# Layer-0 window pick through a three-way bf16 split of x, run-time choice between fast and slow paths, and an earlier base load for the window add

A Trainium2 kernel in raw Bass, reviewed for correctness before it was run.

## The reference

~~~python
import numpy as np
import jax
import jax.numpy as jnp
def _softmax(x, axis=-1):
    return jax.nn.softmax(x, axis=axis)
def _gelu(x):
    return jax.nn.gelu(x, approximate=True)
def _silu(x):
    return jax.nn.silu(x)
def _sigmoid(x):
    return jax.nn.sigmoid(x)
def _layernorm(x, axis=-1, eps=1e-05):
    m = jnp.mean(x, axis=axis, keepdims=True)
    v = jnp.var(x, axis=axis, keepdims=True)
    return (x - m) / jnp.sqrt(v + eps)
def _scatter_add(tgt, idx, src, axis=0):
    return tgt.at[idx].add(src)
def _segment_sum(src, seg, n):
    return jax.ops.segment_sum(src, seg, n)
kernel_name = 'mk_gnn_resnorm_d2_gnn_r8_06acff'
def setup_inputs(seed: int=0):
    np.random.seed(seed)
    _w = jnp.asarray
    def _rec_inputs():
        import jax
        import jax.numpy as jnp
        _gk = jax.random.key(seed)
        x = -0.0005121 + 1.001 * jax.random.normal(jax.random.fold_in(_gk, 1), (12500, 32), jnp.float32)
        src = jax.random.randint(jax.random.fold_in(_gk, 2), (200000,), 0, 12500, jnp.int32)
        dst = jnp.minimum((12500 * jax.random.uniform(jax.random.fold_in(_gk, 3), (200000,)) ** 2.0).astype(jnp.int32), 99999)
        _o = jnp.argsort(dst, stable=True)
        src = src[_o]
        dst = dst[_o]
        edge_attr_4 = 0.00109026 + 0.999989 * jax.random.normal(jax.random.fold_in(_gk, 12), (200000, 4), jnp.float32)
        edge_attr_8 = jax.random.uniform(jax.random.fold_in(_gk, 13), (200000, 8), jnp.float32, 0.0, 1)
        edge_weight = jax.random.uniform(jax.random.fold_in(_gk, 14), (200000,), jnp.float32, 0.0, 1)
        return (x, src, dst, edge_attr_4, edge_attr_8, edge_weight)
    x, src, dst, edge_attr_4, edge_attr_8, edge_weight = _rec_inputs()
    def _L0_gnn_setup():
        import jax, jax.numpy as jnp
        import numpy as np
        N_NODES = 12500
        N_EDGES = 200000
        D_FEAT = 32
        key = jax.random.key(seed)
        k1, k2, k3, k4 = jax.random.split(key, 4)
        features = jax.random.normal(k1, (N_NODES, D_FEAT), dtype=jnp.float32)
        row = jax.random.randint(k2, (N_EDGES,), 0, N_NODES, dtype=jnp.int32)
        col = jax.random.randint(k3, (N_EDGES,), 0, N_NODES, dtype=jnp.int32)
        edge_weight = jax.random.uniform(k4, (N_EDGES,), dtype=jnp.float32)
        return {'features': features, 'row': row, 'col': col, 'edge_weight': edge_weight}
    _L0_gnn_all = _L0_gnn_setup()
    _L0_gnn_in = {k: v for k, v in _L0_gnn_all.items() if k in ()}
    del _L0_gnn_all
    def _L1_gnn_setup():
        import jax, jax.numpy as jnp
        import numpy as np
        MUL = 8
        INV_SQRT3 = float(1.0 / np.sqrt(3.0))
        A_SCALAR = float(np.sqrt(1.0 / 128.0))
        A_VECTOR = float(np.sqrt(3.0 / 128.0))
        SQRT2 = float(np.sqrt(2.0))
        N_NODES, N_EDGES, NUM_BASIS, HIDDEN = (6250, 100000, 8, 256)
        WEIGHT_NUMEL = 4 * MUL * MUL
        k = jax.random.split(jax.random.key(seed), 7)
        node_features = jax.random.normal(k[0], (N_NODES, 4 * MUL), jnp.float32)
        edge_src = jax.random.randint(k[1], (N_EDGES,), 0, N_NODES)
        edge_dst = jax.random.randint(k[2], (N_EDGES,), 0, N_NODES)
        edge_sh = jax.random.normal(k[3], (N_EDGES, 4), jnp.float32)
        edge_scalars = jax.random.uniform(k[4], (N_EDGES, NUM_BASIS), jnp.float32)
        fc_w1 = jax.random.normal(k[5], (NUM_BASIS, HIDDEN), jnp.float32)
        fc_w2 = jax.random.normal(k[6], (HIDDEN, WEIGHT_NUMEL), jnp.float32)
        return dict(node_features=node_features, edge_src=edge_src, edge_dst=edge_dst, edge_sh=edge_sh, edge_scalars=edge_scalars, fc_w1=fc_w1, fc_w2=fc_w2)
    _L1_gnn_all = _L1_gnn_setup()
    _L1_gnn_in = {k: v for k, v in _L1_gnn_all.items() if k in ('fc_w1', 'fc_w2')}
    del _L1_gnn_all
    return {'x': x, 'src': src, 'dst': dst, 'edge_attr_4': edge_attr_4, 'edge_attr_8': edge_attr_8, 'edge_weight': edge_weight, 'L1_gnn_fc_w1': _L1_gnn_in['fc_w1'], 'L1_gnn_fc_w2': _L1_gnn_in['fc_w2']}
def reference(x, src, dst, edge_attr_4, edge_attr_8, edge_weight, L1_gnn_fc_w1, L1_gnn_fc_w2):
    import jax
    import jax.numpy as jnp
    def _L0_gnn_ref(features, row, col, edge_weight):
        import jax, jax.numpy as jnp
        import numpy as np
        N_NODES = 12500
        N_EDGES = 200000
        D_FEAT = 32
        gathered = features[col] * edge_weight[:, None]
        out = jax.ops.segment_sum(gathered, row, num_segments=N_NODES)
        return out
    def _L1_gnn_ref(node_features, edge_src, edge_dst, edge_sh, edge_scalars, fc_w1, fc_w2):
        import jax, jax.numpy as jnp
        import numpy as np
        MUL = 8
        INV_SQRT3 = float(1.0 / np.sqrt(3.0))
        A_SCALAR = float(np.sqrt(1.0 / 128.0))
        A_VECTOR = float(np.sqrt(3.0 / 128.0))
        SQRT2 = float(np.sqrt(2.0))
        N_NODES, N_EDGES, NUM_BASIS, HIDDEN = (6250, 100000, 8, 256)
        WEIGHT_NUMEL = 4 * MUL * MUL
        N = node_features.shape[0]
        E = edge_src.shape[0]
        h = jax.nn.relu(edge_scalars @ (fc_w1 * (1.0 / np.sqrt(NUM_BASIS)))) * SQRT2
        w = (h @ (fc_w2 * (1.0 / np.sqrt(HIDDEN)))).reshape(E, 4, MUL, MUL)
        x = node_features[edge_src]
        s1 = x[:, :MUL]
        v1 = x[:, MUL:].reshape(E, MUL, 3)
        s2 = edge_sh[:, 0]
        v2 = edge_sh[:, 1:4]
        out_s = A_SCALAR * (jnp.einsum('eu,euw->ew', s1 * s2[:, None], w[:, 0]) + INV_SQRT3 * jnp.einsum('eui,ei,euw->ew', v1, v2, w[:, 1]))
        out_v = A_VECTOR * INV_SQRT3 * (jnp.einsum('eu,euw,ei->ewi', s1, w[:, 2], v2) + jnp.einsum('eui,euw->ewi', v1 * s2[:, None, None], w[:, 3]))
        edge_features = jnp.concatenate([out_s, out_v.reshape(E, 3 * MUL)], axis=1)
        node_out = jax.ops.segment_sum(edge_features, edge_dst, num_segments=N)
        return node_out * (1.0 / np.sqrt(E / N))
    x = _layernorm(x + _L0_gnn_ref(x, src, dst, edge_weight), axis=-1)
    x = _layernorm(x + _L1_gnn_ref(x, src, dst, edge_attr_4, edge_attr_8, L1_gnn_fc_w1, L1_gnn_fc_w2), axis=-1)
    return x
_drawn_inputs = setup_inputs
def setup_inputs(seed=0):
    import zlib
    import numpy as np
    out = dict(_drawn_inputs(seed))
    spreads = {}
    factors = {}
    for name, (base, spread) in spreads.items():
        noise = np.random.default_rng([zlib.crc32(name.encode()), seed]).standard_normal(out[name].shape)
        drawn = base * np.exp(spread * noise) if base else spread * noise
        out[name] = jnp.asarray(drawn.astype(out[name].dtype))
    for name, factor in factors.items():
        out[name] = (out[name] * factor).astype(out[name].dtype)
    return out
~~~

## The kernel before

This version passed the check below.

Parts that the change does not touch are left out, as marked.

~~~python
from contextlib import ExitStack
import concourse.bass as bass
from concourse import mybir
F32 = mybir.dt.float32
BF16 = mybir.dt.bfloat16
I32 = mybir.dt.int32
ALU = mybir.AluOpType
ACT = mybir.ActivationFunctionType
AX_X = mybir.AxisListType.X
P = 128
N, E, D = 12500, 200000, 32
MUL, BASIS, HID = 8, 8, 256
T = 4
SB = P * T
U = 8
TURNS = -(-E // (SB * U))
NSB = TURNS * U
EP = NSB * SB
NJ = -(-N // P)
NP = P * NJ
ROWS = NP + P
WIN = P
SLOTS = 4
RING = 8
PRIME = 6
EPS = 1e-5
ESCOLS = 8 * EP // P
ESPART = ESCOLS // TURNS
NSPLIT = 3
KROWS = NSPLIT * NSPLIT * BASIS
CHUNK = 4
def after(s):
    return s + (1 + PRIME)
def spread(ap, axis, count):
    ap = ap.unsqueeze(axis)
    shape = list(ap.shape)
    shape[axis] = count
    return ap.to_broadcast(shape)
def gnn_kernel(nc, x, src, dst, first, weight, sh, es, w1, w2, out):
    tables = [nc.dram_tensor(f"table{t}", [ROWS, D], F32, kind="Internal").ap() for t in range(T)]
    nodes1 = nc.dram_tensor("nodes1", [NP, D], F32, kind="Internal").ap()
    es_split = nc.dram_tensor("es_split", [NSPLIT * BASIS, EP], BF16, kind="Internal").ap()
    ctx = ExitStack()
    with ctx:
        def sb(name, shape, dt=F32):
            return ctx.enter_context(nc.sbuf_tensor(name, shape, dt))
        def sem(name):
            return ctx.enter_context(nc.semaphore(name))
        src_i = sb("src_i", [P, NSB * T], I32)
        dst_i = sb("dst_i", [P, NSB * T], I32)
        first_i = sb("first_i", [P, NSB], I32)
        rel = sb("rel", [P, NSB * T])
        nrel = sb("nrel", [P, NSB * T])
        wgt = sb("wgt", [P, NSB * T])
        sh_sb = sb("sh_sb", [P, NSB * T * 4])
        big = sb("big", [P, ROWS])
        x1 = sb("x1", [P, NJ * D])
        work = sb("work", [P, NJ * D])
# ... lines 59 to 63 left out
        onescol = sb("onescol", [P, 1])
        zeros = sb("zeros", [P, ROWS // P * D // 3])
        trash = sb("trash", [P, 1])
        eps = sb("eps", [P, 1])
        ext = sb("ext", [P, 8])
        flag_i = sb("flag_i", [1, 1], I32)
        w1s = sb("w1s", [KROWS, 6, HID])
        w1p = sb("w1p", [KROWS, NSPLIT, HID], BF16)
        w1m = sb("w1m", [KROWS, NSPLIT])
        w1k = sb("w1k", [KROWS, HID], BF16)
        w2s = sb("w2s", [P, 2, HID])
        keyf = sb("keyf", [P, 2, T])
        oh_b = sb("oh_b", [P, 2, T, WIN], BF16)
        oht = sb("oht", [P, 2, T, P])
        oh = sb("oh", [P, 2, T, WIN])
        same = sb("same", [P, SLOTS, T, P])
        sq = sb("sq", [P, T, WIN])
        junk = sb("junk", [P, T, P])
        dup = sb("dup", [P, 2, 3, T])
        xwin = sb("xwin", [P, SLOTS, D])
        msg = sb("msg", [P, 2, T, D])
        comb = sb("comb", [P, RING, T, D])
        sidx = sb("sidx", [P, RING, T], I32)
        gidx = sb("gidx", [P, SLOTS, T], I32)
        gat = sb("gat", [P, SLOTS, T, D])
        hs = sb("hs", [KROWS, 2, CHUNK * SB], BF16)
        hT = sb("hT", [P, 2, 2, SB])
        vv = sb("vv", [P, T, MUL, 3])
        vdot = sb("vdot", [P, T, MUL])
        prod_s = sb("prod_s", [P, T, MUL, 2 * MUL])
        prod_v = sb("prod_v", [P, T, 4, MUL, MUL])
        red = sb("red", [P, T, 9, MUL])
        es_sb = sb("es_sb", [P, 2 * ESPART])
        es_b = [sb(f"es_b{m}", [P, ESPART], BF16) for m in range(NSPLIT)]
        ps_w = ctx.enter_context(nc.psum_tensor("ps_w", [P, 4, 512], F32))
        ps_h = ctx.enter_context(nc.psum_tensor("ps_h", [P, 2, 512], F32))
        ps_d = ctx.enter_context(nc.psum_tensor("ps_d", [P, 512], F32))
        ps_a = ctx.enter_context(nc.psum_tensor("ps_a", [P, 512], F32))
        es_f = es_sb[:, 0:ESPART]
        es_r = es_sb[:, ESPART:2 * ESPART]
        iota_ps = ps_d[:, 0:P]
        oht_ps = ps_w[:, 0, 0:SB // 2].bitcast(BF16).rearrange("p (t e) -> p t e", t=T)
        x_ps = ps_w[:, 1, 0:T * D].rearrange("p (t f) -> p t f", t=T)
        key_ps0 = ps_w[:, 2, :].rearrange("p (t e) -> p t e", t=T)
        comb_ps0 = ps_w[:, 3, 0:T * D].rearrange("p (t f) -> p t f", t=T)
        key_ps1 = ps_a[:, :].rearrange("p (t e) -> p t e", t=T)
        comb_ps1 = ps_a[:, 0:T * D].rearrange("p (t f) -> p t f", t=T)
        s_edges, s_w, s_sh, s_wload, s_init = map(sem, ("s_edges", "s_w", "s_sh", "s_wload", "s_init"))
        s_const, s_iotab, s_zero, s_step, s_flag, s_flagps = map(
            sem, ("s_const", "s_iotab", "s_zero", "s_step", "s_flag", "s_flagps"))
        s_nrel, s_esdone = sem("s_nrel"), sem("s_esdone")
        s_w1k, s_w2, s_link, s_ext = sem("s_w1k"), sem("s_w2"), sem("s_link"), sem("s_ext")
        s_es, s_esa, s_esb, s_esr, s_esc, s_esout = map(
            sem, ("s_es", "s_esa", "s_esb", "s_esr", "s_esc", "s_esout"))
        s_tab = sem("s_tab")
        s_x1out, s_out = sem("s_x1out"), sem("s_out")
        s_turned, s_turned_read = sem("s_turned"), sem("s_turned_read")
        s_landed = [sem(f"s_landed{n}") for n in range(2)]
        s_centred = [sem(f"s_centred{n}") for n in range(2)]
        s_squared = [sem(f"s_squared{n}") for n in range(2)]
        s_summed = [sem(f"s_summed{n}") for n in range(2)]
        s_std = [sem(f"s_std{n}") for n in range(2)]
        s_normed = [sem(f"s_normed{n}") for n in range(2)]
        def layer_sems(n):
            return {name: sem(f"{name}{n}") for name in (
                "keyf", "oh", "oht_ps", "oht", "key_ps", "same", "key_free", "sidx", "x_ps",
                "msg", "comb_ps", "comb", "retired", "gidx", "hps0", "hps1", "ht0", "ht1",
                "w_ps", "w_free", "pre", "dot", "ps", "pv", "rs", "rv", "scaled",
                "cross", "outer", "sq", "asked", "acc", "added")}
        L = [layer_sems(0), layer_sems(1)]
        s_xwin = [sem(f"s_xwin{q}") for q in range(SLOTS)]
        s_gat = [[sem(f"s_gat{n}_{q}") for q in range(SLOTS)] for n in range(2)]
        s_scat = [[sem(f"s_scat{n}_{t}") for t in range(T)] for n in range(2)]
        s_hs = [sem(f"s_hs{b}") for b in range(2)]
        block = ctx.enter_context(nc.Block())
        def sweep(eng, step, head=0):
            for i in range(head):
                for k in range(U):
                    step(i * U + k, k, i, lambda d: True)
            with eng.Fori(head, TURNS - 1) as i:
                for k in range(U):
                    step(i * U + k, k, i, lambda d: True)
            for k in range(U):
                step((TURNS - 1) * U + k, k, TURNS - 1, lambda d: k + d < U)
        def uses(i, k):
            return i * (U // SLOTS) + k // SLOTS
        def both(eng, program):
            eng.wait_ge(s_flag, 1)
            flag = eng.value_load(flag_i[0:1, 0:1], min_val=0, max_val=1)
            program(False)
        @block.sync
        def _(eng):
            eng.dma_start(dst_i[:, :], dst).then_inc(s_edges, 16)
            eng.dma_start(first_i[:, :], first).then_inc(s_edges, 16)
            eng.dma_start(src_i[:, :], src).then_inc(s_edges, 16)
            eng.dma_start(wgt[:, :], weight).then_inc(s_w, 16)
            for q in range(NSPLIT * NSPLIT):
                eng.dma_start(w1s[q * BASIS:(q + 1) * BASIS, 0, :], w1).then_inc(s_wload, 16)
            eng.dma_start(w2s[:, :, :], w2.rearrange("(c p) n -> p c n", c=2)).then_inc(s_wload, 16)
            eng.dma_start(sh_sb[:, :], sh).then_inc(s_sh, 16)
            eng.dma_start(tables[0].rearrange("(p r) f -> p (r f)", p=P),
                          x.rearrange("(p r) f -> p (r f)", p=P)).then_inc(s_init, 16)
            eng.wait_ge(s_zero, 1)
            for t in range(1, T):
                eng.dma_start(tables[t].rearrange("(p a r) f -> p a (r f)", p=P, a=3),
                                      spread(zeros[:, :], 1, 3)).then_inc(s_init, 16)
            es_out = es_split.rearrange("(m r) (c n) -> m (r c) n", m=NSPLIT, c=P // BASIS)
            es_in = es.rearrange("r (c n) -> (r c) n", c=P // BASIS)
            def split_io(k, i):
                if k == 0:
                    eng.wait_ge(s_esdone, i * 2 + 1)
                    eng.dma_start(es_f, es_in[:, bass.ds(i * ESPART, ESPART)]).then_inc(s_es, 16)
                if k == U - 1:
                    eng.wait_ge(s_esc, i + 1)
                    eng.sem_inc(s_esdone, 1)
                    for m in range(NSPLIT):
                        eng.dma_start(es_out[m, :, bass.ds(i * ESPART, ESPART)], es_b[m][:, :]).then_inc(s_esout, 16)
                    eng.wait_ge(s_esout, i * (16 * NSPLIT) + 16 * NSPLIT)
                    eng.sem_inc(s_esdone, 1)
            def load_tables():
                for t in range(T):
                    eng.dma_start(big[:, t * NJ * D:(t + 1) * NJ * D],
                                  tables[t][0:NP, :].rearrange("(p r) f -> p (r f)", p=P)).then_inc(s_tab, 16)
            def program(fast):
                def window(s, k, i, more):
                    if fast:
                        base = eng.value_load(first_i[0:1, bass.ds(s, 1)], min_val=0, max_val=N - 1)
                        eng.wait_ge(L[0]["x_ps"], after(s - SLOTS))
                        eng.dma_start(xwin[:, k % SLOTS, :], x[bass.ds(base, WIN), :]).then_inc(s_xwin[k % SLOTS], 16)
                    split_io(k, i)
                eng.wait_ge(s_edges, 48)
                eng.sem_inc(s_esdone, 1)
                sweep(eng, window)
                eng.wait_ge(s_landed[0], 1)
                load_tables()
                eng.wait_ge(s_normed[0], 1)
                eng.dma_start(nodes1.rearrange("(p r) f -> p (r f)", p=P), x1[:, :]).then_inc(s_x1out, 16)
                if not fast:
                    eng.wait_ge(s_tab, 16 * T)
                    for t in range(T):
                        eng.dma_start(tables[t].rearrange("(p a r) f -> p a (r f)", p=P, a=3),
                                      spread(zeros[:, :], 1, 3)).then_inc(s_init, 16)
                def scalars(s, k, i, more):
                    if k % CHUNK:
                        return
                    eng.wait_ge(L[1]["hps1"], after(s - CHUNK - 1))
                    b = k // CHUNK
                    for m in range(NSPLIT):
                        eng.dma_start(hs[m * NSPLIT * BASIS:(m + 1) * NSPLIT * BASIS, b, :],
                                      es_split[:, bass.ds(s * SB, CHUNK * SB)]).then_inc(s_hs[b], 16)
                sweep(eng, scalars)
                if not fast:
                    eng.wait_ge(s_landed[1], 1)
                    load_tables()
# ... lines 218 to 223 left out
        def _(eng):
            nc.gpsimd.memset(zeros[:, :], 0.0).then_inc(s_zero, 1)
            nc.gpsimd.iota(iota_sb[:, :], pattern=[[1, P]], base=0, channel_multiplier=0,
                           allow_small_or_imprecise_dtypes=True).then_inc(s_const, 1)
            nc.gpsimd.iota(trash[:, :], pattern=[[0, 1]], base=NP, channel_multiplier=1,
                           allow_small_or_imprecise_dtypes=True).then_inc(s_const, 1)
            nc.gpsimd.memset(eps[:, :], EPS).then_inc(s_const, 1)
            nc.gpsimd.memset(onescol[:, :], 1.0).then_inc(s_const, 1)
# ... lines 232 to 236 left out
            nc.gpsimd.affine_select(out=tri[:, :], in_=tri[:, :], compare_op=ALU.is_gt, fill=0.0,
                                    base=0, pattern=[[-1, P]], channel_multiplier=1).then_inc(s_const, 1)
            for m in (ident, identb):
                nc.gpsimd.affine_select(out=m[:, :], in_=m[:, :], compare_op=ALU.not_equal, fill=1.0,
                                        base=0, pattern=[[-1, P]], channel_multiplier=1).then_inc(s_const, 1)
            nc.gpsimd.affine_select(out=w1m[:, :], in_=w1m[:, :], compare_op=ALU.is_ge, fill=0.0,
                                    base=0, pattern=[[-NSPLIT * BASIS, NSPLIT]],
# ... lines 244 to 248 left out
            def gather(n, s, k, i, table):
                q = k % SLOTS
                eng.wait_ge(L[n]["gidx"], after(s))
                eng.wait_ge(L[n]["msg" if n == 0 else "pv"], after(s - SLOTS))
                eng.sem_inc(L[n]["asked"], 1)
                for t in range(T):
# ... lines 255 to 260 left out
            def scatter(n, s, k, head):
# ... lines 262 to 264 left out
                for t in range(T):
# ... lines 266 to 273 left out
                    ).then_inc(s_scat[n][t], 16)
            def program(fast):
                eng.sem_inc(L[0]["retired"], (RING - 1) * T)
                if fast:
# ... lines 278 to 286 left out
                for t in range(T):
                    eng.wait_ge(s_scat[0][t], NSB * 16)
                eng.sem_inc(s_landed[0], 1)
                eng.wait_ge(s_x1out, 16)
                if fast:
                    sweep(eng, lambda s, k, i, more: gather(1, s, k, i, nodes1))
                else:
                    eng.sem_inc(L[1]["retired"], (RING - 1) * T)
                    for k in range(2):
                        gather(1, k, k, 0, nodes1)
                    def step(s, k, i, more):
                        if more(2):
                            gather(1, s + 2, k + 2, i, nodes1)
                        scatter(1, s, k, first_one(s))
                    sweep(eng, step, head=1)
                    for t in range(T):
                        eng.wait_ge(s_scat[1][t], NSB * 16)
                    eng.sem_inc(s_landed[1], 1)
            both(eng, program)
        @block.scalar
        def _(eng):
            eng.wait_ge(s_const, 13)
            nc.scalar.activation(iota_ps, iota_sb[:, :], ACT.Copy).then_inc(s_iotab, 1)
            def split(k, i):
                if k == 1:
                    eng.wait_ge(s_es, i * 16 + 16)
                    nc.scalar.activation(es_b[0][:, :], es_f, ACT.Copy).then_inc(s_esa, 1)
                if k == 3:
                    eng.wait_ge(s_esr, i + 1)
                    nc.scalar.activation(es_b[1][:, :], es_r, ACT.Copy).then_inc(s_esb, 1)
            def index(n, s, k, i, ids):
                eng.wait_ge(L[n]["msg" if n == 0 else "pv"], after(s - SLOTS))
                nc.scalar.activation(gidx[:, k % SLOTS, :], ids[:, bass.ds(s * T, T)], ACT.Copy)\
                    .then_inc(L[n]["gidx"], 1)
            def one_hot_out(s, k):
                eng.wait_ge(L[0]["oht_ps"], after(s))
                eng.wait_ge(L[0]["x_ps"], after(s - 2))
                nc.scalar.activation(oht[:, k % 2, :, :], oht_ps, ACT.Copy).then_inc(L[0]["oht"], 1)
            def comb_out(n, s, k):
                eng.wait_ge(L[n]["comb_ps"], after(s))
                eng.wait_ge(L[n]["retired"], s * T + T)
                nc.scalar.activation(comb[:, k % RING, :, :], comb_ps0 if n == 0 else comb_ps1, ACT.Copy)\
                    .then_inc(L[n]["comb"], 1)
            def hidden(s, k):
# ... lines 331 to 334 left out
            def one_hot(s, k):
                eng.wait_ge(L[1]["oh"], after(s - 1))
                for t in range(T):
                    last = nc.scalar.activation(sq[:, t, :], iota_sb[:, :], ACT.Square,
                                                bias=nrel[:, bass.ds(s * T + t, 1)])
                last.then_inc(L[1]["sq"], 1)
                eng.wait_ge(L[1]["sq"], after(s))
                eng.wait_ge(L[1]["acc"], after(s - 2))
                nc.scalar.activation(oh[:, k % 2, :, :], sq[:, :, :], ACT.Relu, scale=-1.0, bias=onescol[:, :])\
                    .then_inc(L[1]["oh"], 1)
            def norm(n):
                eng.wait_ge(s_centred[n], 1)
                nc.scalar.activation(big[:, 0:NJ * D], work[:, :], ACT.Square).then_inc(s_squared[n], 1)
                eng.wait_ge(s_summed[n], 1)
                nc.scalar.activation(stat[:, 2, :], stat[:, 1, :], ACT.Sqrt, bias=eps[:, :],
                                     scale=1.0 / D).then_inc(s_std[n], 1)
            def program(fast):
                eng.sem_inc(L[0]["comb"], PRIME)
                eng.sem_inc(L[0]["oht"], PRIME)
# ... lines 354 to 394 left out
        def _(eng):
            eng.wait_ge(s_const, 13)
            eng.wait_ge(s_step, 4)
            nc.tensor.matmul(ps_a[0:1, 0:1], ext[:, 4:5], onescol[:, :], start=True, stop=True).then_inc(s_flagps, 1)
            def one_hot_turn(s, k):
                eng.wait_ge(L[0]["oh"], after(s))
                eng.wait_ge(L[0]["oht"], after(s - 1))
                for t in range(T):
                    last = nc.tensor.transpose(oht_ps[:, t, :], oh_b[:, k % 2, t, :], identb[:, :])
                last.then_inc(L[0]["oht_ps"], 1)
            def keys(n, s, k):
                eng.wait_ge(L[n]["keyf"], after(s))
                eng.wait_ge(L[n]["key_free"], after(s - 1))
                if n == 1:
                    eng.wait_ge(L[1]["comb"], after(s - 1))
                for t in range(T):
                    last = nc.tensor.transpose((key_ps0 if n == 0 else key_ps1)[:, t, :],
                                               keyf[:, k % 2, t:t + 1].to_broadcast([P, P]), ident[:, :])
                last.then_inc(L[n]["key_ps"], 1)
            def pick(s, k, i):
                eng.wait_ge(L[0]["oht"], after(s))
                eng.wait_ge(s_xwin[k % SLOTS], uses(i, k) * 16 + 16)
                eng.wait_ge(L[0]["msg"], after(s - 1))
                for t in range(T):
                    last = nc.tensor.matmul(x_ps[:, t, :], oht[:, k % 2, t, :], xwin[:, k % SLOTS, :],
                                            start=True, stop=True)
                last.then_inc(L[0]["x_ps"], 1)
            def combine(n, s, k):
                eng.wait_ge(L[n]["msg"], after(s))
                eng.wait_ge(L[n]["same"], after(s))
                eng.wait_ge(L[n]["comb"], after(s - 1))
                if n == 1:
                    eng.wait_ge(L[1]["key_free"], after(s))
                for t in range(T):
                    last = nc.tensor.matmul((comb_ps0 if n == 0 else comb_ps1)[:, t, :],
                                            same[:, k % SLOTS, t, :], msg[:, k % 2, t, :], start=True, stop=True)
                last.then_inc(L[n]["comb_ps"], 1)
            def hidden(s, k, i):
                b = k // CHUNK % 2
                if k % CHUNK == 0:
                    eng.wait_ge(s_hs[b], (i + k // U) * (16 * NSPLIT) + 16 * NSPLIT)
                for c in range(2):
                    eng.wait_ge(L[1][f"ht{c}"], after(s - 1))
                    nc.tensor.matmul(ps_h[:, c, :], w1k[:, c * P:(c + 1) * P],
                                     hs[:, b, k % CHUNK * SB:(k % CHUNK + 1) * SB], start=True, stop=True)\
                        .then_inc(L[1][f"hps{c}"], 1)
            def weights(s, k):
# ... lines 442 to 444 left out
                for t in range(T):
                    at = 2 * (k % 2) + t // 2
                    for c in range(2):
                        last = nc.tensor.matmul(ps_w[:, at, t % 2 * HID:(t % 2 + 1) * HID],
                                                hT[:, k % 2, c, t * P:(t + 1) * P], w2s[:, c, :],
                                                start=(c == 0), stop=(c == 1))
                last.then_inc(L[1]["w_ps"], 1)
            def window_sum(s, k):
                eng.wait_ge(L[1]["msg"], after(s))
                eng.wait_ge(L[1]["oh"], after(s))
                eng.wait_ge(L[1]["added"], after(s - 1))
                for t in range(T):
                    last = nc.tensor.matmul(ps_a[0:D, 0:WIN], msg[:, k % 2, t, :], oh[:, k % 2, t, :],
                                            start=(t == 0), stop=(t == T - 1))
                last.then_inc(L[1]["acc"], 1)
            def program(fast):
                for name in ("oht_ps", "key_ps", "x_ps", "comb_ps"):
                    eng.sem_inc(L[0][name], PRIME)
# ... lines 463 to 496 left out
                if fast:
                    eng.wait_ge(L[1]["added"], after(NSB - 1))
                    eng.wait_ge(L[1]["pv"], after(NSB - 1))
                    acc_v = big[0:D, 0:NP].rearrange("f (p j) -> f j p", j=NJ)
                    for j in range(NJ):
# ... lines 502 to 505 left out
                        if j % 16 == 15 or j == NJ - 1:
                            last.then_inc(s_turned, 1)
            both(eng, program)
        @block.vector
        def _(eng):
            V = nc.vector
            eng.wait_ge(s_edges, 48)
            rel_v = rel[:, :].rearrange("p (s t) -> p s t", t=T)
            V.tensor_tensor(rel_v, dst_i[:, :].rearrange("p (s t) -> p s t", t=T),
                            spread(first_i[:, :], 2, T), ALU.subtract).then_inc(s_step, 1)
            eng.wait_ge(s_step, 1)
            V.tensor_scalar(nrel[:, :], rel[:, :], -1.0, None, ALU.mult).then_inc(s_nrel, 1)
            V.tensor_reduce(ext[:, 0:1], rel[:, :], AX_X, ALU.max).then_inc(s_step, 1)
            V.tensor_reduce(ext[:, 1:2], rel[:, :], AX_X, ALU.min).then_inc(s_step, 1)
            eng.wait_ge(s_step, 3)
            V.tensor_scalar(ext[:, 2:3], ext[:, 0:1], WIN - 0.5, None, ALU.is_gt).then_inc(s_ext, 1)
            V.tensor_scalar(ext[:, 3:4], ext[:, 1:2], -0.5, None, ALU.is_lt).then_inc(s_ext, 1)
            eng.wait_ge(s_ext, 2)
            V.tensor_tensor(ext[:, 4:5], ext[:, 2:3], ext[:, 3:4], ALU.add).then_inc(s_step, 1)
            eng.wait_ge(s_flagps, 1)
            V.tensor_scalar(flag_i[:, :], ps_a[0:1, 0:1], 0.5, None, ALU.is_gt).then_inc(s_flag, 1)
            eng.wait_ge(s_wload, 16 * 10)
            eng.wait_ge(s_const, 13)
            w = lambda j: w1s[:, j, :]
            chain = [0]
            def link(ins):
                chain[0] += 1
                ins.then_inc(s_link, 1)
                eng.wait_ge(s_link, chain[0])
            link(V.tensor_copy(w1p[:, 0, :], w(0)))
            link(V.tensor_tensor(w(1), w(0), w1p[:, 0, :], ALU.subtract))
            link(V.tensor_copy(w1p[:, 1, :], w(1)))
            link(V.tensor_tensor(w(2), w(1), w1p[:, 1, :], ALU.subtract))
            link(V.tensor_copy(w1p[:, 2, :], w(2)))
            link(V.tensor_scalar(w(3), w1p[:, 0, :], w1m[:, 0:1], None, ALU.mult))
            link(V.scalar_tensor_tensor(w(4), w1p[:, 1, :], w1m[:, 1:2], w(3), ALU.mult, ALU.add))
            V.scalar_tensor_tensor(w1k[:, :], w1p[:, 2, :], w1m[:, 2:3], w(4), ALU.mult, ALU.add)\
                .then_inc(s_w1k, 1)
            scale = (1.0 / HID ** 0.5) * (1.0 / 128.0) ** 0.5 / (E / N) ** 0.5
            link(V.tensor_scalar(w2s[:, :, :], w2s[:, :, :], scale, None, ALU.mult))
            V.tensor_scalar(w2s[:, :, 2 * MUL * MUL:3 * MUL * MUL], w2s[:, :, 2 * MUL * MUL:3 * MUL * MUL],
                            1.0 / 3.0 ** 0.5, None, ALU.mult).then_inc(s_w2, 1)
            def split(k, i):
                if k == 2:
                    eng.wait_ge(s_esa, i + 1)
                    V.tensor_tensor(es_r, es_f, es_b[0][:, :], ALU.subtract).then_inc(s_esr, 1)
                if k == 4:
                    eng.wait_ge(s_esb, i + 1)
                    V.tensor_tensor(es_b[2][:, :], es_r, es_b[1][:, :], ALU.subtract).then_inc(s_esc, 1)
            def key_cast(n, s, k, ids):
                eng.wait_ge(L[n]["sidx"], after(s - 2))
                V.tensor_copy(keyf[:, k % 2, :], ids[:, bass.ds(s * T, T)]).then_inc(L[n]["keyf"], 1)
            def one_hot(s, k):
                eng.wait_ge(L[0]["oht_ps"], after(s - 2))
# ... lines 560 to 562 left out
            def dedupe(n, s, k):
# ... lines 564 to 566 left out
                eng.wait_ge(L[n]["key_ps"], after(s))
                eng.wait_ge(L[n]["comb"], after(s - SLOTS))
                V.tensor_tensor(same[:, k % SLOTS, :, :], key_ps, spread(keyf[:, b, :], 2, P), ALU.is_equal)\
                    .then_inc(L[n]["same"], 1)
                for t in range(T):
                    last = V.scalar_tensor_tensor(junk[:, t, :], key_ps[:, t, :], keyf[:, b, t:t + 1], tri[:, :],
                                                  ALU.is_equal, ALU.mult, accum_out=dup[:, b, 0, t:t + 1])
                last.then_inc(L[n]["key_free"], 1)
                V.tensor_scalar(dup[:, b, 1, :], keyf[:, b, :], -1.0, trash[:, :], ALU.mult, ALU.add)\
                    .then_inc(L[n]["scaled"], 1)
# ... lines 577 to 584 left out
            def message(s, k, i, fast):
                eng.wait_ge(L[0]["comb"], after(s - 2))
                if fast:
                    eng.wait_ge(L[0]["x_ps"], after(s))
                    rows = x_ps
                else:
                    eng.wait_ge(s_gat[0][k % SLOTS], uses(i, k) * 16 * T + 16 * T)
                    rows = gat[:, k % SLOTS, :, :]
                V.tensor_tensor(msg[:, k % 2, :, :], rows, spread(wgt[:, bass.ds(s * T, T)], 2, D), ALU.mult)\
# ... lines 594 to 601 left out
            def tensor_product(s, k, between):
# ... lines 603 to 608 left out
                eng.wait_ge(L[1]["pre"], after(s))
                V.tensor_reduce(vdot[:, :, :], vv[:, :, :, :], AX_X, ALU.add).then_inc(L[1]["dot"], 1)
                vec = gat[:, q, :, MUL:D].rearrange("p t (u i) -> p t u i", i=3)
                for c in range(3):
                    V.tensor_tensor(prod_v[:, :, c, :, :],
                                    wv[:, :, 3 * m2:4 * m2].rearrange("p t (u w) -> p t u w", u=MUL),
                                    spread(vec[:, :, :, c], 3, MUL), ALU.mult)
                eng.wait_ge(L[1]["dot"], after(s))
                V.tensor_tensor(prod_v[:, :, 3, :, :], wv[:, :, 2 * m2:3 * m2].rearrange("p t (u w) -> p t u w", u=MUL),
                                spread(vdot[:, :, :], 3, MUL), ALU.mult).then_inc(L[1]["pv"], 1)
                eng.wait_ge(L[1]["ps"], after(s))
                V.tensor_reduce(red[:, :, 0:2, :].rearrange("p t c w -> p t (c w)"),
                                prod_s[:, :, :, :].rearrange("p t u n -> p t n u"), AX_X, ALU.add)\
                    .then_inc(L[1]["rs"], 1)
                eng.wait_ge(L[1]["pv"], after(s))
                V.tensor_reduce(red[:, :, 2:6, :], prod_v[:, :, :, :, :].rearrange("p t c u w -> p (t c) w u"),
                                AX_X, ALU.add).then_inc(L[1]["rv"], 1)
                eng.wait_ge(L[1]["rs"], after(s))
                V.tensor_tensor(red[:, :, 6:9, :], spread(red[:, :, 0, :], 2, 3),
                                spread(sh_at(s)[:, :, 1:4], 3, MUL), ALU.mult).then_inc(L[1]["cross"], 1)
                eng.wait_ge(L[1]["rv"], after(s))
                V.tensor_tensor(red[:, :, 1:5, :].rearrange("p t c w -> p t (c w)"),
                                red[:, :, 1:5, :].rearrange("p t c w -> p t (c w)"),
                                spread(sh_at(s)[:, :, 0], 2, 4 * MUL), ALU.mult).then_inc(L[1]["outer"], 1)
                between()
                eng.wait_ge(L[1]["cross"], after(s))
                eng.wait_ge(L[1]["outer"], after(s))
                V.tensor_tensor(msg[:, k % 2, :, :], red[:, :, 1:5, :].rearrange("p t c w -> p t (c w)"),
                                red[:, :, 5:9, :].rearrange("p t c w -> p t (c w)"), ALU.add)\
                    .then_inc(L[1]["msg"], 1)
            def add_window(s, k):
                base = eng.value_load(first_i[0:1, bass.ds(s, 1)], min_val=0, max_val=N - 1)
                eng.wait_ge(L[1]["acc"], after(s))
                eng.wait_ge(L[1]["added"], after(s - 1))
                V.tensor_tensor(big[0:D, bass.ds(base, WIN)], ps_a[0:D, 0:WIN], big[0:D, bass.ds(base, WIN)],
                                ALU.add).then_inc(L[1]["added"], 1)
            def table_sum():
                for t in range(1, T):
                    V.tensor_tensor(work[:, :], big[:, 0:NJ * D] if t == 1 else work[:, :],
                                    big[:, t * NJ * D:(t + 1) * NJ * D], ALU.add).then_inc(s_link, 1)
                    chain[0] += 1
                    eng.wait_ge(s_link, chain[0])
            def norm(n, dest):
                zv = work[:, :].rearrange("p (j f) -> p j f", f=D)
                link(V.tensor_reduce(stat[:, 0, :], zv, AX_X, ALU.add))
                link(V.tensor_scalar(stat[:, 3, :], stat[:, 0, :], -1.0 / D, None, ALU.mult))
                V.tensor_tensor(zv, zv, spread(stat[:, 3, :], 2, D), ALU.add).then_inc(s_centred[n], 1)
                eng.wait_ge(s_squared[n], 1)
                V.tensor_reduce(stat[:, 1, :], big[:, 0:NJ * D].rearrange("p (j f) -> p j f", f=D),
                                AX_X, ALU.add).then_inc(s_summed[n], 1)
                eng.wait_ge(s_std[n], 1)
                link(V.reciprocal(stat[:, 3, :], stat[:, 2, :]))
                V.tensor_tensor(dest[:, :].rearrange("p (j f) -> p j f", f=D), zv,
                                spread(stat[:, 3, :], 2, D), ALU.mult).then_inc(s_normed[n], 1)
            def program(fast):
# ... lines 664 to 689 left out
                eng.wait_ge(s_tab, 16 * T)
                table_sum()
                norm(0, x1)
                if fast:
                    link(V.memset(big[0:D, :], 0.0))
                eng.wait_ge(s_sh, 16)
                def step1(s, k, i, more, head=False):
                    if not fast:
                        key_cast(1, s, k, dst_i)
                        dedupe(1, s, k)
                    pre(s, k, i)
                    first_s = isinstance(s, int) and s == 0
                    tensor_product(s, k, lambda: fast and not first_s and add_window(s - 1, k))
                sweep(eng, step1, head=1)
                if fast:
                    add_window(NSB - 1, U - 1)
                if fast:
                    for g in range(-(-NJ // 16)):
                        eng.wait_ge(s_turned, g + 1)
                        j0, j1 = 16 * g, min(NJ, 16 * g + 16)
                        part = ps_w[:, g % 4, 0:(j1 - j0) * D].rearrange("p (j f) -> p j f", f=D)
                        last = add_nodes(j0, j1, part)
                        last.then_inc(s_turned_read, 1)
                    eng.wait_ge(s_turned_read, -(-NJ // 16))
                else:
                    eng.wait_ge(s_tab, 32 * T)
                    table_sum()
                    link(V.tensor_copy(big[:, 0:NJ * D], work[:, :]))
                    link(add_nodes(0, NJ, big[:, 0:NJ * D].rearrange("p (j f) -> p j f", f=D)))
                norm(1, work)
                chain[0] = saved
            def add_nodes(j0, j1, part):
                xv = x1[:, j0 * D:j1 * D].rearrange("p (j f) -> p j f", f=D)
                wv = work[:, j0 * D:j1 * D].rearrange("p (j f) -> p j f", f=D)
                V.tensor_tensor(wv[:, :, 0:MUL], xv[:, :, 0:MUL], part[:, :, 0:MUL], ALU.add)
                return V.tensor_tensor(wv[:, :, MUL:D].rearrange("p j (w i) -> p j w i", i=3),
                                       xv[:, :, MUL:D].rearrange("p j (w i) -> p j w i", i=3),
                                       part[:, :, MUL:D].rearrange("p j (i w) -> p j w i", i=3), ALU.add)
            both(eng, program)
def kernel(x, src, dst, edge_attr_4, edge_attr_8, edge_weight, L1_gnn_fc_w1, L1_gnn_fc_w2):
# ... lines 730 to 753 left out
    args = [nc.dram_tensor(name, a.shape, mybir.dt.from_np(a.dtype), kind="ExternalInput").ap()
            for name, a in arrays.items()]
    out = nc.dram_tensor("out", (NP, D), F32, kind="ExternalOutput").ap()
# ... lines 757 to 760 left out
~~~

## The change

The layer-0 pick on TensorE becomes three bf16 matmuls per tile instead of one fp32 matmul. At the start, x is split into three bf16 parts whose sum is x; the parts are stored interleaved per row in `x_split`, and each window load brings all three. The kernel branches on the flag again, so inputs whose destinations fit the 128-row windows take the fast path and others the general one. In layer 1, `add_window` loads its base register ahead of the instructions that precede the add, so the register load overlaps other work.

~~~diff
--- before.py
+++ after.py
@@ -38,8 +38,9 @@
     return ap.to_broadcast(shape)
 def gnn_kernel(nc, x, src, dst, first, weight, sh, es, w1, w2, out):
     tables = [nc.dram_tensor(f"table{t}", [ROWS, D], F32, kind="Internal").ap() for t in range(T)]
     nodes1 = nc.dram_tensor("nodes1", [NP, D], F32, kind="Internal").ap()
+    x_split = nc.dram_tensor("x_split", [ROWS, NSPLIT * D], BF16, kind="Internal").ap()
     es_split = nc.dram_tensor("es_split", [NSPLIT * BASIS, EP], BF16, kind="Internal").ap()
     ctx = ExitStack()
     with ctx:
         def sb(name, shape, dt=F32):
@@ -73,15 +74,15 @@
         w1k = sb("w1k", [KROWS, HID], BF16)
         w2s = sb("w2s", [P, 2, HID])
         keyf = sb("keyf", [P, 2, T])
         oh_b = sb("oh_b", [P, 2, T, WIN], BF16)
-        oht = sb("oht", [P, 2, T, P])
+        oht = sb("oht", [P, 2, T, P], BF16)
         oh = sb("oh", [P, 2, T, WIN])
         same = sb("same", [P, SLOTS, T, P])
         sq = sb("sq", [P, T, WIN])
         junk = sb("junk", [P, T, P])
         dup = sb("dup", [P, 2, 3, T])
-        xwin = sb("xwin", [P, SLOTS, D])
+        xwin = sb("xwin", [P, SLOTS, NSPLIT * D], BF16)
         msg = sb("msg", [P, 2, T, D])
         comb = sb("comb", [P, RING, T, D])
         sidx = sb("sidx", [P, RING, T], I32)
         gidx = sb("gidx", [P, SLOTS, T], I32)
@@ -98,8 +99,12 @@
         ps_w = ctx.enter_context(nc.psum_tensor("ps_w", [P, 4, 512], F32))
         ps_h = ctx.enter_context(nc.psum_tensor("ps_h", [P, 2, 512], F32))
         ps_d = ctx.enter_context(nc.psum_tensor("ps_d", [P, 512], F32))
         ps_a = ctx.enter_context(nc.psum_tensor("ps_a", [P, 512], F32))
+        XC = ROWS // P * D
+        x_f, x_r = big[:, 0:XC], big[:, XC:2 * XC]
+        x_parts = big[:, 2 * XC:2 * XC + NSPLIT * XC // 2].bitcast(BF16)
+        x_b = x_parts.rearrange("p (r m f) -> p m r f", m=NSPLIT, f=D)
         es_f = es_sb[:, 0:ESPART]
         es_r = es_sb[:, ESPART:2 * ESPART]
         iota_ps = ps_d[:, 0:P]
         oht_ps = ps_w[:, 0, 0:SB // 2].bitcast(BF16).rearrange("p (t e) -> p t e", t=T)
@@ -110,8 +115,10 @@
         comb_ps1 = ps_a[:, 0:T * D].rearrange("p (t f) -> p t f", t=T)
         s_edges, s_w, s_sh, s_wload, s_init = map(sem, ("s_edges", "s_w", "s_sh", "s_wload", "s_init"))
         s_const, s_iotab, s_zero, s_step, s_flag, s_flagps = map(
             sem, ("s_const", "s_iotab", "s_zero", "s_step", "s_flag", "s_flagps"))
+        s_xin, s_xa, s_xr, s_xb, s_xc, s_xsplit = map(
+            sem, ("s_xin", "s_xa", "s_xr", "s_xb", "s_xc", "s_xsplit"))
         s_nrel, s_esdone = sem("s_nrel"), sem("s_esdone")
         s_w1k, s_w2, s_link, s_ext = sem("s_w1k"), sem("s_w2"), sem("s_link"), sem("s_ext")
         s_es, s_esa, s_esb, s_esr, s_esc, s_esout = map(
             sem, ("s_es", "s_esa", "s_esb", "s_esr", "s_esc", "s_esout"))
@@ -149,11 +156,15 @@
             return i * (U // SLOTS) + k // SLOTS
         def both(eng, program):
             eng.wait_ge(s_flag, 1)
             flag = eng.value_load(flag_i[0:1, 0:1], min_val=0, max_val=1)
-            program(False)
+            with eng.If(flag == 0):
+                program(True)
+            with eng.Else():
+                program(False)
         @block.sync
         def _(eng):
+            eng.dma_start(x_f, x.rearrange("(p r) f -> p (r f)", p=P)).then_inc(s_xin, 16)
             eng.dma_start(dst_i[:, :], dst).then_inc(s_edges, 16)
             eng.dma_start(first_i[:, :], first).then_inc(s_edges, 16)
             eng.dma_start(src_i[:, :], src).then_inc(s_edges, 16)
             eng.dma_start(wgt[:, :], weight).then_inc(s_w, 16)
@@ -188,11 +199,14 @@
                 def window(s, k, i, more):
                     if fast:
                         base = eng.value_load(first_i[0:1, bass.ds(s, 1)], min_val=0, max_val=N - 1)
                         eng.wait_ge(L[0]["x_ps"], after(s - SLOTS))
-                        eng.dma_start(xwin[:, k % SLOTS, :], x[bass.ds(base, WIN), :]).then_inc(s_xwin[k % SLOTS], 16)
+                        eng.dma_start(xwin[:, k % SLOTS, :], x_split[bass.ds(base, WIN), :]).then_inc(s_xwin[k % SLOTS], 16)
                     split_io(k, i)
+                eng.wait_ge(s_xc, 1)
+                eng.dma_start(x_split.rearrange("(p r) f -> p (r f)", p=P), x_parts).then_inc(s_xsplit, 16)
                 eng.wait_ge(s_edges, 48)
+                eng.wait_ge(s_xsplit, 16)
                 eng.sem_inc(s_esdone, 1)
                 sweep(eng, window)
                 eng.wait_ge(s_landed[0], 1)
                 load_tables()
@@ -306,8 +320,13 @@
         @block.scalar
         def _(eng):
             eng.wait_ge(s_const, 13)
             nc.scalar.activation(iota_ps, iota_sb[:, :], ACT.Copy).then_inc(s_iotab, 1)
+            x_rows = [v.rearrange("p (r f) -> p r f", f=D) for v in (x_f, x_r)]
+            eng.wait_ge(s_xin, 16)
+            nc.scalar.activation(x_b[:, 0], x_rows[0], ACT.Copy).then_inc(s_xa, 1)
+            eng.wait_ge(s_xr, 1)
+            nc.scalar.activation(x_b[:, 1], x_rows[1], ACT.Copy).then_inc(s_xb, 1)
             def split(k, i):
                 if k == 1:
                     eng.wait_ge(s_es, i * 16 + 16)
                     nc.scalar.activation(es_b[0][:, :], es_f, ACT.Copy).then_inc(s_esa, 1)
@@ -415,10 +434,12 @@
                 eng.wait_ge(L[0]["oht"], after(s))
                 eng.wait_ge(s_xwin[k % SLOTS], uses(i, k) * 16 + 16)
                 eng.wait_ge(L[0]["msg"], after(s - 1))
                 for t in range(T):
-                    last = nc.tensor.matmul(x_ps[:, t, :], oht[:, k % 2, t, :], xwin[:, k % SLOTS, :],
-                                            start=True, stop=True)
+                    for m in range(NSPLIT):
+                        last = nc.tensor.matmul(x_ps[:, t, :], oht[:, k % 2, t, :],
+                                                xwin[:, k % SLOTS, m * D:(m + 1) * D],
+                                                start=(m == 0), stop=(m == NSPLIT - 1))
                 last.then_inc(L[0]["x_ps"], 1)
             def combine(n, s, k):
                 eng.wait_ge(L[n]["msg"], after(s))
                 eng.wait_ge(L[n]["same"], after(s))
@@ -523,8 +544,13 @@
             eng.wait_ge(s_ext, 2)
             V.tensor_tensor(ext[:, 4:5], ext[:, 2:3], ext[:, 3:4], ALU.add).then_inc(s_step, 1)
             eng.wait_ge(s_flagps, 1)
             V.tensor_scalar(flag_i[:, :], ps_a[0:1, 0:1], 0.5, None, ALU.is_gt).then_inc(s_flag, 1)
+            x_rows = [v.rearrange("p (r f) -> p r f", f=D) for v in (x_f, x_r)]
+            eng.wait_ge(s_xa, 1)
+            V.tensor_tensor(x_rows[1], x_rows[0], x_b[:, 0], ALU.subtract).then_inc(s_xr, 1)
+            eng.wait_ge(s_xb, 1)
+            V.tensor_tensor(x_b[:, 2], x_rows[1], x_b[:, 1], ALU.subtract).then_inc(s_xc, 1)
             eng.wait_ge(s_wload, 16 * 10)
             eng.wait_ge(s_const, 13)
             w = lambda j: w1s[:, j, :]
             chain = [0]
@@ -622,27 +648,30 @@
                     .then_inc(L[1]["rs"], 1)
                 eng.wait_ge(L[1]["pv"], after(s))
                 V.tensor_reduce(red[:, :, 2:6, :], prod_v[:, :, :, :, :].rearrange("p t c u w -> p (t c) w u"),
                                 AX_X, ALU.add).then_inc(L[1]["rv"], 1)
+                add = between()
                 eng.wait_ge(L[1]["rs"], after(s))
                 V.tensor_tensor(red[:, :, 6:9, :], spread(red[:, :, 0, :], 2, 3),
                                 spread(sh_at(s)[:, :, 1:4], 3, MUL), ALU.mult).then_inc(L[1]["cross"], 1)
                 eng.wait_ge(L[1]["rv"], after(s))
                 V.tensor_tensor(red[:, :, 1:5, :].rearrange("p t c w -> p t (c w)"),
                                 red[:, :, 1:5, :].rearrange("p t c w -> p t (c w)"),
                                 spread(sh_at(s)[:, :, 0], 2, 4 * MUL), ALU.mult).then_inc(L[1]["outer"], 1)
-                between()
+                add()
                 eng.wait_ge(L[1]["cross"], after(s))
                 eng.wait_ge(L[1]["outer"], after(s))
                 V.tensor_tensor(msg[:, k % 2, :, :], red[:, :, 1:5, :].rearrange("p t c w -> p t (c w)"),
                                 red[:, :, 5:9, :].rearrange("p t c w -> p t (c w)"), ALU.add)\
                     .then_inc(L[1]["msg"], 1)
             def add_window(s, k):
                 base = eng.value_load(first_i[0:1, bass.ds(s, 1)], min_val=0, max_val=N - 1)
-                eng.wait_ge(L[1]["acc"], after(s))
-                eng.wait_ge(L[1]["added"], after(s - 1))
-                V.tensor_tensor(big[0:D, bass.ds(base, WIN)], ps_a[0:D, 0:WIN], big[0:D, bass.ds(base, WIN)],
-                                ALU.add).then_inc(L[1]["added"], 1)
+                def add():
+                    eng.wait_ge(L[1]["acc"], after(s))
+                    eng.wait_ge(L[1]["added"], after(s - 1))
+                    V.tensor_tensor(big[0:D, bass.ds(base, WIN)], ps_a[0:D, 0:WIN], big[0:D, bass.ds(base, WIN)],
+                                    ALU.add).then_inc(L[1]["added"], 1)
+                return add
             def table_sum():
                 for t in range(1, T):
                     V.tensor_tensor(work[:, :], big[:, 0:NJ * D] if t == 1 else work[:, :],
                                     big[:, t * NJ * D:(t + 1) * NJ * D], ALU.add).then_inc(s_link, 1)
@@ -698,12 +727,12 @@
                         key_cast(1, s, k, dst_i)
                         dedupe(1, s, k)
                     pre(s, k, i)
                     first_s = isinstance(s, int) and s == 0
-                    tensor_product(s, k, lambda: fast and not first_s and add_window(s - 1, k))
+                    tensor_product(s, k, lambda: add_window(s - 1, k) if fast and not first_s else lambda: None)
                 sweep(eng, step1, head=1)
                 if fast:
-                    add_window(NSB - 1, U - 1)
+                    add_window(NSB - 1, U - 1)()
                 if fast:
                     for g in range(-(-NJ // 16)):
                         eng.wait_ge(s_turned, g + 1)
                         j0, j1 = 16 * g, min(NJ, 16 * g + 16)
~~~

## The check

The check is the build for the chip, then a run in the instruction-level simulator with its race detector on. The run must end, and the outputs must be finite and agree with the reference within bounds. The ways it can end:

A. it passes
B. a data race: two accesses to the same memory (SBUF, PSUM or DRAM) that nothing orders, a PSUM bank conflict among them
C. a semaphore race: a wait that different increments can meet, or an increment or clear that is not ordered with a wait and can change what the wait sees
D. deadlock or hang: instructions wait on each other for ever, whether the build finds the cycle, the simulator stops, or the run times out
E. NaN or inf turns up in an output or on the way
F. wrong values: finite, but they differ from the reference by more than the check allows
G. a read of memory that was never written or still holds another tile's data, or an access out of bounds
H. the build refuses the kernel: no space, an operand or instruction that the hardware rules do not allow, or a check of the builder such as low-precision accumulation
I. the chip stops the program with an error

## The review, before the run

**Split buffers in `big`.** XC is 99·32 = 3168, so `x_f` is columns 0–3168, `x_r` 3168–6336 and `x_parts` 6336–11088, inside 12672. The bitcast gives 9504 bf16, which is 99·3·32 and matches `x_split` as `(p r) f` with 96 columns. All three `x_b` planes are written over all 99 rows, so the store reads nothing unwritten.

**Order of the split.**
- The DMA increments `s_xin`; ScalarE waits for 16, writes plane 0 and increments `s_xa`.
- VectorE writes `x_r` and increments `s_xr`; ScalarE writes plane 1 and increments `s_xb`.
- VectorE writes plane 2 and increments `s_xc`. Its read-back of `x_r` is covered by the `s_xr`/`s_xb` round trip.
- No cycle: `s_xin` is issued first on sync. VectorE's earlier wait on `s_flagps` needs only constants and `s_step`. Sync waits on `s_xc` only inside `program`.

**Reuse of `big`.** Its next visible writer is `load_tables`, after `s_landed[0]`. Sync has by then passed `eng.wait_ge(s_xsplit, 16)`, which follows `s_xc`, so every reader and writer of the split is finished. The 13 `s_const` increments fit the constant tiles alone, leaving no hidden memset of `big`.

**`x_split` in DRAM.** The window loads begin after the same `s_xsplit` wait. The largest base is 12499; plus 128 it is 12627, below 12672.

**`xwin` and `oht`.** A load into a slot waits for `L[0]["x_ps"]` at `after(s - SLOTS)`, so the last pick from that slot has finished. Each slot has its own semaphore and one DMA in flight. `oht` is rewritten only after `x_ps` of s − 2. Both matmul operands are now bf16. SBUF use falls by 2048 bytes per partition for `oht` and rises by 256 for `xwin`.

**PSUM in `pick`.** The three matmuls of a tile run consecutively, with `start=(m == 0)`. The Trainium skill's PSUM page says a starting matmul clears the bits of the whole bank, not its data. Tile t's sum is complete before t + 1 starts, so nothing is lost. Bank 1 holds only `x_ps` in layer 0. The increment is on the last of 12 matmuls, and `msg` of s − 1 guards the overwrite.

**`between`.** The lambda parses as `add_window(...)` or an empty lambda, so `add()` is always callable. The final add is called with `()`. The add keeps its place and its waits on `acc` and `added`; only the `value_load` moves, and `first_i` landed before `s_edges` reached 48. The `msg` half is still rewritten only after `acc` of s − 1.

**Numerics.** Three bf16 parts carry about 24 bits. The one-hot is exact and the sum is in fp32, so the pick is nearly the fp32 one.

**Semaphores.** About 134 are named, below the 256 on the core, of which some are reserved. The six new ones are incremented once each.

**Least trust: the restored branch.** The earlier version traced only `program(False)`, so its pass says nothing about the fast code. For the drawn input, 512 sorted edges span about 64 nodes at the sparse end, where there are 8 edges per node; the flag should be 0 and the fast path runs.
- The `PRIME` of 6 covers the look-back `after(s - SLOTS)`, which needs 3 at s = 0.
- `window_sum` waits for `added` of s − 1, and the add waits for `acc`, so bank `ps_a` alternates cleanly.
- `big[0:D]` is cleared through `link` after norm 0, whose ScalarE round trip ends earlier readers. The closing transposes wait for the last `added` and `pv`.
- `chain[0] = saved` makes both branches count `s_link` from the same value.

The omitted TensorE and ScalarE loop order is unchanged by the diff but cannot be read here. It is the main remaining risk for a hang or race.

Chances: A 78%, B 6%, C 2%, D 4%, E 1%, F 3%, G 2%, H 4%, I 0%.
Forecast: A

## The result

The version passed the check.

## Which parts matter

Each of these was run through the same check:

- the change without its part at lines 310 to 420 (from `def split(k, i):`) of the kernel before: was refused by the build ("AssertionError: matmul output free dimension mismatch: expected 96 (rhs free dimension), but got 32 /   line 522, in _: both(eng, program) /   line 161, in both: program(True)")
- the change without its part at lines 633 to 705 (from `between()`) of the kernel before: failed with a data race ("RaceCondition: Single-core race (core 0) / READ(big) without proper synchronization with prior op WRITE(big) which is DVE instruction #4462, but this READ is only synchronized with DVE instructions through #4461. / Prior Instruction I-7180 : DVE TensorTensor out=[dt.float32@big_set:R[DVE_tmp_7183][[12672, 32], [1, 128]]] in=[dt.float32@ps_a_set:[[512, 32], [1, 128]], dt.float32@big_set:R[DVE_tmp_7183][[12672, 32], [1, 128]]] op=AluOpType.add  update:S[added1]++1")

## Why

The change has three risky places: the staging of x, the regrouped matmuls in `pick`, and the fast branch that is traced again.

**Staging of x.** `x_f`, `x_r` and `x_parts` all live in `big`, at columns 0–3168, 3168–6336 and 6336–11088 of 12672. The steps form one chain. The load increments `s_xin` and ScalarE's first copy increments `s_xa`. VectorE's residual increments `s_xr`, ScalarE's second copy `s_xb`, and VectorE's last subtract `s_xc`. Sync then stores `x_parts` and holds the sweep behind `eng.wait_ge(s_xsplit, 16)`. That wait orders every window load after the store to DRAM. It also ends the last use of the staging area before `load_tables()` rewrites `big`. Without it, the first window loads would have nothing ordering them after the store (not run).

**The pick.** Each tile now runs three bf16 matmuls into one 32-column slice, with `start=(m == 0), stop=(m == NSPLIT - 1)`. The three are consecutive, so a tile's sum is complete before the next tile's starting matmul. Had every m been given `start=True, stop=True`, only the third, smallest part would have survived (not run). Each residual is taken against the rounded bf16 value, so a later part holds what the earlier ones lost. The layouts have to change together. With lines 310 to 420 left as before, the old matmul met the 96-column `xwin` and was refused: "expected 96 (rhs free dimension), but got 32". The trace in that message passes through `program(True)`, so the build covers the fast branch.

**The window add.** `add_window(s - 1, k)` now loads the base at once and returns a function. `add = between()` performs the load early, and `add()` performs the update where the old call stood. The waits inside are unchanged: `acc` at `after(s)` and `added` at `after(s - 1)`. For window 0 the second wait is `after(-1)`, which is 6. That equals `PRIME`, assuming the omitted lines prime `added` so. Each later window then needs every earlier add, provided each window is added once.

The second run shows what breaks this. Its removed part starts at the later `between()`, line 633. The inserted `add = between()` lies above that line, so it most likely stayed. With the old `add_window`, both calls then emit a full add for the same window.

The second copy waits for the same `added` value as the first, which is already met. It reads `big` while the first copy's write is unordered. The report fits: the prior write is a TensorTensor on `big` at a register offset that increments `added1`, and the read is "only synchronized" through the DVE instruction before it. The Trainium skill's page "VectorE: DVE Perf Modes" reports stale reads when a DVE instruction reads what the one directly before it wrote with no semaphore between them. It also reports that one intervening DVE instruction removes them, and here two stand between the copies, so what the report shows is a missing order, not a stale value seen on a chip.

That report also indicates that the fast branch was reached in simulation, because this add is emitted only when `fast` is true.

**Not settled.** The report does not name the reading instruction, so the duplicated add is an inference from line positions. The loop order of TensorE and ScalarE lies partly in omitted lines. No run tested a missing `s_xsplit` wait, wrong start flags or fewer than three parts. The general branch is built, but nothing shows that this version executes it.

## On a chip

The pass leaves open whether three bf16 matmuls and the earlier base load save time on a chip; nothing shown measures it. It also says little about the `program(False)` branch at run time, since the race report from the reduced version points to the fast branch for this input; that rests on the code and the tool message.

## The review in hindsight

The forecast was right. Two steps decided it: following x from `s_xin` to `s_xsplit`, and noting in `between` that "only the `value_load` moves", with the waits on `acc` and `added` kept.

The review was also right to put least trust in the restored branch and to reason that "the flag should be 0 and the fast path runs". The build trace shows that `program(True)` is traced, and the race report on the register-offset add supports that it ran.

One point was left implicit. The `between` paragraph checked that `add()` is callable and that its waits are intact, but did not state what those waits rest on: exactly one add per window. A second add with the same `after(s - 1)` threshold passes at once, which most likely explains the reduced run's race. The pair `add = between()` and `add()`, set beside the function that `add_window` now returns, shows the single add without any run.

## What to carry to other kernels

When a callback that issued instructions is changed to return one that does, check every call site, so that each piece of work is issued exactly once. A wait on the count of earlier trips does not order two copies within one trip. When an operand's layout is widened, change the producer, the load and every consumer together; here a consumer left behind was refused for its free size. When a branch was not traced before, the earlier pass says nothing about it, so trace it as new code.
